# A change to a kernel

A Trainium2 kernel in raw Bass. Each change is traced through the code before it is run; then its result is given, and at the end why.

## The kernel

This version passes the check below. Parts that the changes do not touch are left out, as marked.

~~~python
from contextlib import ExitStack
import concourse.bass as bass
from concourse import mybir
ALU = mybir.AluOpType
ACT = mybir.ActivationFunctionType
F32 = mybir.dt.float32
F32R = mybir.dt.float32r
U32 = mybir.dt.uint32
AX_X = mybir.AxisListType.X
P = 128
HALF = 512
CHUNK = 32
LN_EPS, RMS_EPS = 1e-5, 1e-6
XN_MAX = 60000.0
DT_MIN, DT_MAX = 0.001, 2.0
DECAY_MAX, CUM_DECAY_MAX = 20.0, 80.0
POST = 3
MIX_NORM = 10
MIX_DT, MIX_V, MIX_VS, MIX_GATE = 15, 17, 18, 21
MIX_HEADS = 26
MIX_OUT = 28
PRE_NORM, PRE_ROUTE = 2, 4
def macaron_kernel(nc, x, wpack, gate_w, proj, vecs, rope, out):
    B, N, D = x.shape
    E = gate_w.shape[1]
    F = (wpack.shape[2] - 1) // (2 + 1 / P)
    F = int(round(F))
    FT = F // P
    NT = N // P
    NCH = N // CHUNK
    TOP = 2
    SLOTS = TOP * FT
    PASSES = 2 * B
    PACK = wpack.shape[2]
    B1_AT, W2_AT, B2_AT = F, F + FT, 2 * F + FT
    HBUF = 4
    assert D == P and N == 2 * HALF and PACK == 2 * F + FT + 1
    H = vecs.shape[1] - 4 - 3
    DH = D // H
    with ExitStack() as ctx:
        def sb(name, shape, dt=F32):
            return ctx.enter_context(nc.sbuf_tensor(name, shape, dt))
        def sem(name):
            return ctx.enter_context(nc.semaphore(name))
        hid_ps = ctx.enter_context(nc.psum_tensor("hid_ps", [P, 2, N], F32))
        y_ps = ctx.enter_context(nc.psum_tensor("y_ps", [P, N], F32))
        aux_ps = ctx.enter_context(nc.psum_tensor("aux_ps", [P, N], F32))
# ... lines 48 to 76 left out
        coef = sb("coef", [P, 2, TOP])
# ... lines 78 to 87 left out
        PAD = 3
# ... lines 89 to 91 left out
        silu = sb("silu", [P, N])
# ... lines 93 to 95 left out
        decay = sb("decay", [P, N])
# ... lines 97 to 102 left out
        carry = sb("carry", [P, NCH])
# ... lines 104 to 111 left out
        gated = sb("gated", [P, N])
        def first_of(t):
            return t[:, :].rearrange("p (c t) -> p c t", t=CHUNK)[:, :, 0]
        def last_of(t):
            return t[:, :].rearrange("p (c t) -> p c t", t=CHUNK)[:, :, CHUNK - 1]
# ... lines 117 to 135 left out
        m_stats_step, m_aggr_done, m_pool_step = sem("m_stats_step"), sem("m_aggr_done"), sem("m_pool_step")
        m_h_done, m_norm_done, x_plus_h = sem("m_h_done"), sem("m_norm_done"), sem("x_plus_h")
# ... lines 138 to 141 left out
        decay_sum, decay_done, dstep_done, first_done = (
            sem("decay_sum"), sem("decay_done"), sem("dstep_done"), sem("first_done"))
        cumd_done, ncd_done, small_done = sem("cumd_done"), sem("ncd_done"), sem("small_done")
        alpha_exp, small_exp, alpha_done = sem("alpha_exp"), sem("small_exp"), sem("alpha_done")
        v_up, v_cos, vs_up, v_sin, v_rot, u_ready = (
            sem("v_up"), sem("v_cos"), sem("vs_up"), sem("v_sin"), sem("v_rot"), sem("u_ready"))
        local_done, carry_done, carry_scaled, u_seeded, final_done = (
            sem("local_done"), sem("carry_done"), sem("carry_scaled"), sem("u_seeded"), sem("final_done"))
        gate_up, gate_tanh, heads_up, gated_done, out_up, x_mixed = (
            sem("gate_up"), sem("gate_tanh"), sem("heads_up"), sem("gated_done"), sem("out_up"), sem("x_mixed"))
        PERIOD = 2 * SLOTS
        LAST = PASSES * PERIOD + POST + 2
        def after_pass(step, offset):
            q, r = divmod(step - offset, PERIOD)
            return [q - 1] if r == 0 and 1 <= q <= PASSES else []
        def mixer_at(step, offset):
            return [b for b in after_pass(step, offset) if b < B]
        def before_pass(step, offset):
            q, r = divmod(step - offset, PERIOD)
            return [q + 1] if r == 0 and 0 <= q < PASSES - 1 else []
        def up_at(step):
            return [step // 2] if step % 2 == 0 and step // 2 < PASSES * SLOTS else []
        def down_at(step):
            return [step // 2 - 1] if step % 2 == 1 and 1 <= step // 2 <= PASSES * SLOTS else []
        block = ctx.enter_context(nc.Block())
        @block.sync
        def _(sp):
            def load_x(b):
                sp.dma_start(xt[:, b, :, :], x[b].rearrange("(t p) d -> p t d", p=P)).then_inc(x_in[b], 16)
            def load_experts(q):
                if q >= 2:
                    sp.wait_ge(hid_used, SLOTS * (q - 1))
                    sp.wait_ge(bias2_ready, q - 1)
                sp.wait_ge(index_ready, q + 1)
                src = []
                for k in range(TOP):
                    e = sp.value_load(top_i[0:1, k:k + 1], min_val=0, max_val=E - 1)
                    src.append(wpack[bass.ds(e, 1), :, :].rearrange("e p n -> p (e n)"))
                    sp.dma_start(w_sb[:, q % 2, k, 0:W2_AT], src[k][:, 0:W2_AT]).then_inc(w1_in[q % 2], 16)
                for k in range(TOP):
                    sp.dma_start(w_sb[:, q % 2, k, W2_AT:], src[k][:, W2_AT:]).then_inc(w2_in[q % 2], 16)
            x0 = x[0].rearrange("(t p) d -> p t d", p=P)
            sp.dma_start(xt[:, 0, 0:NT // 2, :], x0[:, 0:NT // 2, :]).then_inc(x_in[0], 16)
            sp.dma_start(gate_sb[:, :], gate_w).then_inc(small_in, 16)
            load_x(1)
            load_experts(0)
            load_x(2)
            load_x(3)
            for step in range(LAST):
                for q in after_pass(step, POST + 1):
                    if q >= B:
                        sp.wait_ge(x_updated, q + 1)
                        sp.dma_start(out[q - B].rearrange("(t p) d -> p t d", p=P),
                                     xt[:, q - B, :, :]).then_inc(out_done, 16)
                for q in before_pass(step, PRE_ROUTE):
                    load_experts(q)
            sp.wait_ge(out_done, 16 * B)
        @block.gpsimd
        def _(pool):
            pool.dma_start(proj_sb[:, :, :], proj.rearrange("p (k n) -> p k n", n=P)).then_inc(proj_in, 16)
            pool.dma_start(rope_sb[:, :, :], rope.rearrange("k p n -> p k n")).then_inc(rope_in, 16)
            nc.gpsimd.memset(ident[:, :], 0.0).then_inc(made_ident, 1)
            pool.wait_ge(made_ident, 1)
            nc.gpsimd.affine_select(out=ident[:, :], in_=ident[:, :], compare_op=ALU.not_equal, fill=1.0,
                                    base=0, pattern=[[-1, P]], channel_multiplier=1).then_inc(made_ident, 1)
            nc.gpsimd.memset(neg_half[:, :, :], -0.5).then_inc(made_const, 1)
            nc.gpsimd.memset(ones[:, :], 1.0).then_inc(made_const, 1)
            nc.gpsimd.memset(xs[:, 0:PAD], 0.0).then_inc(made_const, 1)
            nc.gpsimd.memset(dstep[:, 0:1], 0.0).then_inc(made_const, 1)
            nc.gpsimd.memset(small[:, 1, 0:1], 0.0).then_inc(made_const, 1)
            nc.gpsimd.memset(cum_cap[:, :], CUM_DECAY_MAX).then_inc(made_const, 1)
            def pass_rstd(q):
                pool.wait_ge(f_aggr_done, NT * (q + 1))
                if q:
                    pool.wait_ge(f_norm_done, NT * q)
                nc.gpsimd.tensor_scalar(f_ve[:, :], f_mv[:, :, 1], LN_EPS, None, ALU.add).then_inc(f_var_eps, 1)
                pool.wait_ge(f_var_eps, q + 1)
                nc.gpsimd.tensor_tensor(f_rstd[:, :], f_ve[:, :], neg_half[:, 0, :], ALU.pow).then_inc(f_rstd_done, 1)
            def scale_w2(q):
                pool.wait_ge(w2_in[q % 2], 16 * TOP * (q // 2 + 1))
                pool.wait_ge(coef_ready, TOP * (q + 1))
                for k in range(TOP):
                    w2 = w_sb[:, q % 2, k, W2_AT:W2_AT + F]
                    nc.gpsimd.tensor_scalar(w2, w2, coef[:, q % 2, k:k + 1], None, ALU.mult).then_inc(w2_scaled, 1)
            def mixer_rms(b):
                pool.wait_ge(m_aggr_done, NT * (b + 1))
                if b:
                    pool.wait_ge(m_h_done, NT * b)
                nc.gpsimd.tensor_scalar(m_var[:, 0, :], m_mv[:, :, 1], LN_EPS, None, ALU.add).then_inc(m_pool_step, 1)
                nc.gpsimd.tensor_scalar(m_var[:, 1, :], m_mv[:, :, 1], 1.0 + RMS_EPS, LN_EPS * RMS_EPS,
                                        ALU.mult, ALU.add).then_inc(m_pool_step, 1)
                pool.wait_ge(m_pool_step, 3 * b + 2)
                nc.gpsimd.tensor_tensor(m_inv[:, :, :], m_var[:, :, :], neg_half[:, :, :],
                                        ALU.pow).then_inc(m_pool_step, 1)
            def mixer_residual(b):
                pool.wait_ge(m_h_done, NT * (b + 1))
                xb = xt[:, b, :, :]
                nc.gpsimd.tensor_tensor(xb, xb, m_h[:, :, :], ALU.add).then_inc(x_plus_h, 1)
            pool.wait_ge(made_const, 2)
            pass_rstd(0)
            nc.gpsimd.memset(in_chunk[:, :], 1.0).then_inc(made_const, 1)
            pool.wait_ge(made_const, 7)
            nc.gpsimd.memset(first_of(in_chunk), 0.0).then_inc(made_const, 1)
            scale_w2(0)
            for step in range(LAST):
                for q in before_pass(step, 0):
                    pass_rstd(q)
                for b in mixer_at(step, POST):
                    mixer_rms(b)
                for b in mixer_at(step, POST + 4):
                    mixer_residual(b)
                for q in before_pass(step, PRE_ROUTE + 3):
                    scale_w2(q)
        @block.scalar
        def _(act):
            def turn_z(q):
                act.wait_ge(f_turned, q + 1)
                if q >= 2:
                    act.wait_ge(hid_up, SLOTS * (q - 1))
                if q:
                    act.wait_ge(zwide_ready, q)
                nc.scalar.activation(z_hi[:, q % 2, :], aux_ps[:, :], ACT.Copy,
                                     accum_out=zsum[:, :]).then_inc(zt_ready, 1)
            def top_tanh(q):
                act.wait_ge(diff_ready, q + 1)
                nc.scalar.activation(top_t[:, :], top_d[:, :], ACT.Tanh, scale=0.5 / N).then_inc(tanh_ready, 1)
            def split_w1(q):
                act.wait_ge(w1_in[q % 2], 16 * TOP * (q // 2 + 1))
                if q >= 2:
                    act.wait_ge(hid_up, SLOTS * (q - 1))
                for k in range(TOP):
                    nc.scalar.activation(w1_hi[:, q % 2, k, :], w_sb[:, q % 2, k, 0:F],
                                         ACT.Copy).then_inc(w1_hi_ready, 1)
            def gelu(slot):
                q, t = divmod(slot, SLOTS)
                act.wait_ge(hid_up, slot + 1)
                if slot >= HBUF:
                    act.wait_ge(hid_used, slot - HBUF + 1)
                k, f = divmod(t, FT)
                bias = w_sb[:, q % 2, k, B1_AT + f:B1_AT + f + 1]
                nc.scalar.activation(hid[:, slot % HBUF, :], hid_ps[:, slot % 2, :], ACT.Gelu,
                                     bias=bias).then_inc(hid_ready, 1)
            def pass_out(q):
                act.wait_ge(hid_used, SLOTS * (q + 1))
                act.wait_ge(bias2_ready, q + 1)
                if q:
                    act.wait_ge(y_turned, q)
                nc.scalar.activation(yt[:, :], y_ps[:, :], ACT.Identity,
                                     bias=bias2[:, q % 2, :]).then_inc(yt_ready, 1)
            def mixer_scale(b):
                act.wait_ge(m_turned, b + 1)
                if b:
                    act.wait_ge(conv_step, 4 * b)
                nc.scalar.activation(xs[:, PAD:], aux_ps[:, :], ACT.Copy, scale=norm_scale).then_inc(xs_ready, 1)
            def mixer_silu(b):
                act.wait_ge(conv_step, 4 * (b + 1))
                if b:
                    act.wait_ge(silu_done, b)
                nc.scalar.activation(xc_tanh[:, :], xc[:, :], ACT.Tanh, scale=0.5).then_inc(silu_tanh, 1)
            def mixer_dt(b):
                act.wait_ge(dt_up, b + 1)
                if b:
                    act.wait_ge(dt_done, b)
                nc.scalar.preload_act_table_set("natural_log_exp_and_others")
                nc.scalar.activation(dt_e[:, :], aux_ps[:, :], ACT.Exp, bias=dt_bias).then_inc(dt_exp, 1)
                act.wait_ge(dt_exp, b + 1)
                nc.scalar.activation(dt_raw[:, :], dt_e[:, :], ACT.Ln, bias=1.0).then_inc(dt_ln, 1)
            def mixer_decay(b):
                act.wait_ge(dstep_done, b + 1)
                if b:
                    act.wait_ge(final_done, b)
                nc.scalar.preload_act_table_set("natural_log_exp_and_others")
                nc.scalar.activation(alpha[:, :], dstep[:, :], ACT.Exp).then_inc(alpha_exp, 1)
                act.wait_ge(small_done, b + 1)
                nc.scalar.activation(small_e[:, :, :], small[:, :, :], ACT.Exp).then_inc(small_exp, 1)
            def mixer_gate(b):
                act.wait_ge(gate_up, b + 1)
                if b:
                    act.wait_ge(gated_done, b)
                nc.scalar.activation(gate_t[:, :], aux_ps[:, :], ACT.Tanh, scale=0.5).then_inc(gate_tanh, 1)
            x0 = x[0].rearrange("(t p) d -> p t d", p=P)
            act.dma_start(xt[:, 0, NT // 2:, :], x0[:, NT // 2:, :]).then_inc(x_in_tail, 16)
            act.dma_start(vec_sb[:, :], vecs).then_inc(vecs_in, 16)
            turn_z(0)
            top_tanh(0)
            split_w1(0)
            act.wait_ge(vecs_in, 16)
            act.wait_ge(made_const, 6)
            for step in range(LAST):
                for b in mixer_at(step, MIX_DT - 1):
                    mixer_silu(b)
                for slot in up_at(step):
                    gelu(slot)
                for q in after_pass(step, 1):
                    pass_out(q)
                for q in before_pass(step, PRE_NORM):
                    turn_z(q)
                for q in before_pass(step, PRE_ROUTE):
                    top_tanh(q)
                for q in before_pass(step, PRE_ROUTE + 3):
                    split_w1(q)
                for b in mixer_at(step, MIX_NORM):
                    mixer_scale(b)
                for b in mixer_at(step, MIX_DT):
                    mixer_dt(b)
                for b in mixer_at(step, MIX_V + 3):
                    mixer_decay(b)
                for b in mixer_at(step, MIX_GATE):
                    mixer_gate(b)
        @block.tensor
        def _(pe):
            def up(slot):
                q, t = divmod(slot, SLOTS)
                k, f = divmod(t, FT)
                if f == 0:
                    pe.wait_ge(w1_hi_ready, TOP * q + k + 1)
                    pe.wait_ge(w1_lo_ready, TOP * q + k + 1)
                if t == 0:
                    pe.wait_ge(zt_ready, q + 1)
                    pe.wait_ge(zlo_ready, q + 1)
                if slot >= 2:
                    pe.wait_ge(hid_ready, slot - 1)
                rows = slice(f * P, (f + 1) * P)
                hi, lo = w1_hi[:, q % 2, k, rows], w1_lo[:, q % 2, k, rows]
                for w, z, first, end in ((hi, z_hi, True, False), (hi, z_lo, False, False), (lo, z_hi, False, True)):
                    for h in range(2):
                        cols = slice(h * HALF, (h + 1) * HALF)
                        last = nc.tensor.matmul(hid_ps[:, slot % 2, cols], w, z[:, q % 2, cols],
                                                start=first, stop=end)
                last.then_inc(hid_up, 1)
            def down(slot):
                q, t = divmod(slot, SLOTS)
                k, f = divmod(t, FT)
                pe.wait_ge(hid_ready, slot + 1)
                if t == 0:
                    pe.wait_ge(w2_scaled, TOP * (q + 1))
                    if q:
                        pe.wait_ge(yt_ready, q)
                w2 = w_sb[:, q % 2, k, W2_AT + f * P:W2_AT + (f + 1) * P]
                for h in range(2):
                    cols = slice(h * HALF, (h + 1) * HALF)
                    last = nc.tensor.matmul(y_ps[:, cols], w2, hid[:, slot % HBUF, cols],
                                            start=t == 0, stop=t == SLOTS - 1)
                last.then_inc(hid_used, 1)
            reader = []
            def take_aux(*next_reader):
                if reader:
                    pe.wait_ge(*reader.pop())
                reader.append(next_reader)
            def turn(tiles):
                for t in range(NT):
                    last = nc.tensor.transpose(aux_ps[:, t * P:(t + 1) * P], tiles(t), ident[:, :])
                return last
            def project(w, src):
                for h in range(2):
                    cols = slice(h * HALF, (h + 1) * HALF)
                    last = nc.tensor.matmul(aux_ps[:, cols], w, src[:, cols], start=True, stop=True)
                return last
            def pre_norm(q):
                pe.wait_ge(f_norm_done, NT * (q + 1))
                take_aux(zlo_ready, q + 1)
                turn(lambda t: f_tok[:, t, :]).then_inc(f_turned, 1)
            def pre_route(q):
                pe.wait_ge(zwide_ready, q + 1)
                take_aux(logits_read, q + 1)
                nc.tensor.matmul(aux_ps[:, 0:E], zsum_wide[:, :], gate_sb[:, :],
                                 start=True, stop=True).then_inc(logits_up, 1)
            def post(q):
                pe.wait_ge(yt_ready, q + 1)
                take_aux(x_updated, q + 1)
                turn(lambda t: yt[:, t * P:(t + 1) * P]).then_inc(y_turned, 1)
            def mixer_norm(b):
                pe.wait_ge(m_norm_done, NT * (b + 1))
                take_aux(xs_ready, b + 1)
                turn(lambda t: m_tok[:, t, :]).then_inc(m_turned, 1)
            def mixer_dt(b):
                pe.wait_ge(silu_done, b + 1)
                if b == 0:
                    pe.wait_ge(made_proj, 1)
                take_aux(dt_exp, b + 1)
                project(proj_sb[:, 0, :], silu).then_inc(dt_up, 1)
            def mixer_v(b):
                take_aux(v_cos, b + 1)
                project(proj_sb[:, 1, :], silu).then_inc(v_up, 1)
            def mixer_vs(b):
                take_aux(v_sin, b + 1)
                project(proj_sb[:, 2, :], silu).then_inc(vs_up, 1)
            def mixer_gate(b):
                take_aux(gate_tanh, b + 1)
                project(proj_sb[:, 3, :], silu).then_inc(gate_up, 1)
            def mixer_heads(b):
                pe.wait_ge(final_done, b + 1)
                if b == 0:
                    pe.wait_ge(made_mix, H)
                take_aux(gated_done, b + 1)
                project(mix_sb[:, :, :].rearrange("p m d -> p (m d)"), final).then_inc(heads_up, 1)
            def mixer_out(b):
                pe.wait_ge(gated_done, b + 1)
                take_aux(x_mixed, b + 1)
                for t in range(NT):
                    cols = slice(t * P, (t + 1) * P)
                    last = nc.tensor.matmul(aux_ps[:, cols], gated[:, cols], proj_sb[:, 4, :],
                                            start=True, stop=True)
                last.then_inc(out_up, 1)
            pe.wait_ge(made_ident, 2)
            pre_norm(0)
            pe.wait_ge(small_in, 16)
            pre_route(0)
            for step in range(LAST):
                for slot in up_at(step):
                    up(slot)
                for slot in down_at(step):
                    down(slot)
                for q in after_pass(step, POST):
                    post(q)
                for q in before_pass(step, PRE_NORM):
                    pre_norm(q)
                for q in before_pass(step, PRE_ROUTE):
                    pre_route(q)
                for b in mixer_at(step, MIX_NORM):
                    mixer_norm(b)
                for b in mixer_at(step, MIX_DT):
                    mixer_dt(b)
                for b in mixer_at(step, MIX_V):
                    mixer_v(b)
                for b in mixer_at(step, MIX_VS):
                    mixer_vs(b)
                for b in mixer_at(step, MIX_GATE):
                    mixer_gate(b)
                for b in mixer_at(step, MIX_HEADS):
                    mixer_heads(b)
                for b in mixer_at(step, MIX_OUT):
                    mixer_out(b)
        @block.vector
        def _(dve):
            V = nc.vector
            def pass_stats(q):
                b = q % B
                if q < B:
                    dve.wait_ge(x_in[b], 16)
                else:
                    dve.wait_ge(x_mixed, b + 1)
                if q:
                    dve.wait_ge(f_rstd_done, q)
                for t in range(NT):
                    if q == 0 and t == NT // 2:
                        dve.wait_ge(x_in_tail, 16)
                    V.bn_stats(f_stat[:, t, :], xt[:, b, t, :]).then_inc(f_stats_step, 1)
                for t in range(NT):
                    dve.wait_ge(f_stats_step, NT * q + t + 1)
                    V.bn_aggr(f_mv[:, t, :], f_stat[:, t, :]).then_inc(f_aggr_done, 1)
            def pass_normalise(q):
                dve.wait_ge(f_rstd_done, q + 1)
                if q:
                    dve.wait_ge(f_turned, q)
                dve.wait_ge(f_aggr_done, NT * (q + 1))
                for t in range(NT):
                    V.tensor_scalar(f_tok[:, t, :], xt[:, q % B, t, :], f_mv[:, t, 0:1], f_rstd[:, t:t + 1],
                                    ALU.subtract, ALU.mult).then_inc(f_norm_done, 1)
            def split_z(q):
                if q >= 2:
                    dve.wait_ge(hid_up, SLOTS * (q - 1))
                V.tensor_tensor(z_lo[:, q % 2, :], aux_ps[:, :], z_hi[:, q % 2, :].bitcast(F32),
                                ALU.subtract).then_inc(zlo_ready, 1)
            def split_w1(q):
                if q >= 2:
                    dve.wait_ge(hid_up, SLOTS * (q - 1))
                for k in range(TOP):
                    dve.wait_ge(w1_hi_ready, TOP * q + k + 1)
                    V.tensor_tensor(w1_lo[:, q % 2, k, :], w_sb[:, q % 2, k, 0:F],
                                    w1_hi[:, q % 2, k, :].bitcast(F32), ALU.subtract).then_inc(w1_lo_ready, 1)
            def widen_sum(q):
                dve.wait_ge(zt_ready, q + 1)
                if q:
                    dve.wait_ge(logits_up, q)
                V.tensor_scalar(zsum_wide[:, :], ones[:, :], zsum[:, 0:1], None, ALU.mult).then_inc(zwide_ready, 1)
                split_z(q)
            def route(q):
                dve.wait_ge(logits_up, q + 1)
                V.tensor_copy(logit[:, :], aux_ps[:, 0:E]).then_inc(logits_read, 1)
                dve.wait_ge(logits_read, q + 1)
                V.max(top_v[:, :], logit[:, :]).then_inc(top_ready, 1)
                dve.wait_ge(top_ready, q + 1)
                if q:
                    dve.wait_ge(w2_in[(q - 1) % 2], 16 * TOP * ((q - 1) // 2 + 1))
                V.max_index(top_i[:, :], top_v[:, :], logit[:, :]).then_inc(index_ready, 1)
                if q:
                    dve.wait_ge(tanh_ready, q)
                V.tensor_tensor(top_d[:, :], top_v[:, 0:1], top_v[:, 1:2], ALU.subtract).then_inc(diff_ready, 1)
            def coefficients(q):
                dve.wait_ge(tanh_ready, q + 1)
                for k in range(TOP):
                    V.tensor_scalar(coef[:, q % 2, k:k + 1], top_t[:, :], 0.25 if k == 0 else -0.25, 0.25,
                                    ALU.mult, ALU.add).then_inc(coef_ready, 1)
            def out_bias(q):
                dve.wait_ge(w2_in[q % 2], 16 * TOP * (q // 2 + 1))
                dve.wait_ge(coef_ready, TOP * (q + 1))
                b2 = [w_sb[:, q % 2, k, B2_AT:B2_AT + 1] for k in range(TOP)]
                V.tensor_scalar(bias2a[:, :], b2[0], coef[:, q % 2, 0:1], None, ALU.mult).then_inc(bias2a_ready, 1)
                dve.wait_ge(bias2a_ready, q + 1)
                V.scalar_tensor_tensor(bias2[:, q % 2, :], b2[1], coef[:, q % 2, 1:2], bias2a[:, :],
                                       ALU.mult, ALU.add).then_inc(bias2_ready, 1)
            def update_x(q):
                dve.wait_ge(y_turned, q + 1)
                xb = xt[:, q % B, :, :].rearrange("p t d -> p (t d)")
                V.tensor_tensor(xb, aux_ps[:, :], xb, ALU.add).then_inc(x_updated, 1)
            def mixer_stats(b):
                dve.wait_ge(x_updated, b + 1)
                for t in range(NT):
                    V.bn_stats(m_stat[:, t, :], xt[:, b, t, :]).then_inc(m_stats_step, 1)
                if b:
                    dve.wait_ge(m_pool_step, 3 * b)
                for t in range(NT):
                    dve.wait_ge(m_stats_step, NT * b + t + 1)
                    V.bn_aggr(m_mv[:, t, :], m_stat[:, t, :]).then_inc(m_aggr_done, 1)
            def mixer_normalise(b):
                dve.wait_ge(m_pool_step, 3 * (b + 1))
                dve.wait_ge(m_aggr_done, NT * (b + 1))
                if b:
                    dve.wait_ge(m_turned, b)
                for t in range(NT):
                    V.tensor_scalar(m_tok[:, t, :], xt[:, b, t, :], m_mv[:, t, 0:1], m_inv[:, 1, t:t + 1],
                                    ALU.subtract, ALU.mult).then_inc(m_norm_done, 1)
                if b:
                    dve.wait_ge(x_plus_h, b)
                for t in range(NT):
                    V.tensor_scalar(m_h[:, t, :], xt[:, b, t, :], m_mv[:, t, 0:1], m_inv[:, 0, t:t + 1],
                                    ALU.subtract, ALU.mult).then_inc(m_h_done, 1)
            def mixer_conv(b):
                dve.wait_ge(xs_ready, b + 1)
                V.tensor_scalar(xs[:, PAD:], xs[:, PAD:], XN_MAX, -XN_MAX, ALU.min, ALU.max).then_inc(xs_clipped, 1)
                dve.wait_ge(xs_clipped, b + 1)
                V.tensor_scalar(xc[:, :], xs[:, 0:N], conv_w[:, 0:1], conv_b, ALU.mult, ALU.add).then_inc(conv_step, 1)
                for k in range(1, 4):
                    dve.wait_ge(conv_step, 4 * b + k)
                    V.scalar_tensor_tensor(xc[:, :], xs[:, k:k + N], conv_w[:, k:k + 1], xc[:, :],
                                           ALU.mult, ALU.add).then_inc(conv_step, 1)
            def mixer_silu(b):
                dve.wait_ge(silu_tanh, b + 1)
                if b:
                    dve.wait_ge(gate_up, b)
                V.scalar_tensor_tensor(silu[:, :], xc_tanh[:, :], 1.0, xc[:, :],
                                       ALU.add, ALU.mult).then_inc(silu_done, 1)
            def mixer_decay(b):
                dve.wait_ge(dt_ln, b + 1)
                V.tensor_scalar(dt_t[:, :], dt_raw[:, :], DT_MIN, DT_MAX, ALU.max, ALU.min).then_inc(dt_done, 1)
                dve.wait_ge(dt_done, b + 1)
                V.tensor_tensor_scan(decay[:, :], in_chunk[:, :], dt_t[:, :], 0.0,
                                     ALU.mult, ALU.add).then_inc(decay_sum, 1)
                dve.wait_ge(decay_sum, b + 1)
                V.tensor_scalar(decay[:, :], decay[:, :], DECAY_MAX, None, ALU.min).then_inc(decay_done, 1)
                dve.wait_ge(decay_done, b + 1)
                if b:
                    dve.wait_ge(alpha_exp, b)
                V.tensor_tensor(dstep[:, 1:N], decay[:, 0:N - 1], decay[:, 1:N], ALU.subtract).then_inc(dstep_done, 1)
                if b:
                    dve.wait_ge(small_exp, b)
                V.tensor_scalar(small[:, 0, :], first_of(decay), -1.0, None, ALU.mult).then_inc(first_done, 1)
                V.tensor_tensor_scan(cumd[:, :], last_of(decay), cum_cap[:, :], 0.0,
                                     ALU.add, ALU.min).then_inc(cumd_done, 1)
                dve.wait_ge(cumd_done, b + 1)
                V.tensor_scalar(ncd[:, :], cumd[:, :], cumd[:, 0:1], DECAY_MAX,
                                ALU.subtract, ALU.min).then_inc(ncd_done, 1)
                dve.wait_ge(ncd_done, b + 1)
                V.tensor_tensor(small[:, 1, 1:NCH], ncd[:, 0:NCH - 1], ncd[:, 1:NCH],
                                ALU.subtract).then_inc(small_done, 1)
                dve.wait_ge(v_sin, b + 1)
                V.tensor_tensor(vr[:, :], va[:, :], vb[:, :], ALU.add).then_inc(v_rot, 1)
                dve.wait_ge(v_rot, b + 1)
                V.tensor_tensor(u[:, :], vr[:, :], dt_t[:, :], ALU.mult).then_inc(u_ready, 1)
            def mixer_cos(b):
                dve.wait_ge(v_up, b + 1)
                V.tensor_tensor(va[:, :], aux_ps[:, :], rope_sb[:, 0, :], ALU.mult).then_inc(v_cos, 1)
            def mixer_sin(b):
                dve.wait_ge(vs_up, b + 1)
                V.tensor_tensor(vb[:, :], aux_ps[:, :], rope_sb[:, 1, :], ALU.mult).then_inc(v_sin, 1)
            def mixer_scan(b):
                dve.wait_ge(alpha_exp, b + 1)
                V.memset(first_of(alpha), 0.0).then_inc(alpha_done, 1)
                dve.wait_ge(alpha_done, b + 1)
                dve.wait_ge(u_ready, b + 1)
                V.tensor_tensor_scan(local[:, :], alpha[:, :], u[:, :], 0.0, ALU.mult, ALU.add).then_inc(local_done, 1)
                dve.wait_ge(local_done, b + 1)
                dve.wait_ge(small_exp, b + 1)
                V.tensor_tensor_scan(carry[:, 1:NCH], last_of(local)[:, 0:NCH - 1], small_e[:, 1, 1:NCH], 0.0,
                                     ALU.add, ALU.mult).then_inc(carry_done, 1)
                dve.wait_ge(carry_done, b + 1)
                V.tensor_tensor(carry_p[:, 1:NCH], carry[:, 1:NCH], small_e[:, 0, 1:NCH],
                                ALU.mult).then_inc(carry_scaled, 1)
                dve.wait_ge(carry_scaled, b + 1)
                V.tensor_tensor(first_of(u)[:, 1:NCH], first_of(u)[:, 1:NCH], carry_p[:, 1:NCH],
                                ALU.add).then_inc(u_seeded, 1)
                dve.wait_ge(u_seeded, b + 1)
                if b:
                    dve.wait_ge(heads_up, b)
                V.tensor_tensor_scan(final[:, :], alpha[:, :], u[:, :], 0.0, ALU.mult, ALU.add).then_inc(final_done, 1)
            def mixer_gated(b):
                dve.wait_ge(gate_tanh, b + 1)
                dve.wait_ge(heads_up, b + 1)
                if b:
                    dve.wait_ge(out_up, b)
                V.scalar_tensor_tensor(gated[:, :], gate_t[:, :], 1.0, aux_ps[:, :],
                                       ALU.add, ALU.mult).then_inc(gated_done, 1)
            def mixer_add(b):
                dve.wait_ge(out_up, b + 1)
                dve.wait_ge(x_plus_h, b + 1)
                xb = xt[:, b, :, :].rearrange("p t d -> p (t d)")
                V.tensor_tensor(xb, aux_ps[:, :], xb, ALU.add).then_inc(x_mixed, 1)
            pass_stats(0)
            pass_normalise(0)
            dve.wait_ge(made_const, 2)
            widen_sum(0)
            route(0)
            coefficients(0)
            split_w1(0)
            dve.wait_ge(proj_in, 16)
            flat = proj_sb[:, :, :].rearrange("p k n -> p (k n)")
            V.tensor_scalar(flat, flat, 0.5, None, ALU.mult).then_inc(made_proj, 1)
            dve.wait_ge(made_ident, 2)
            dve.wait_ge(vecs_in, 16)
            V.tensor_reduce(head_eye[:, :], ident[:, :].rearrange("p (h d) -> p d h", d=DH), AX_X,
                            ALU.add).then_inc(made_proj, 1)
            dve.wait_ge(made_proj, 2)
            for m in range(H):
                V.tensor_scalar(mix_sb[:, m, :], head_eye[:, :], mix_col[:, m:m + 1], None,
                                ALU.mult).then_inc(made_mix, 1)
            out_bias(0)
            dve.wait_ge(made_const, 8)
            dve.wait_ge(rope_in, 16)
            for step in range(LAST):
                for q in before_pass(step, 0):
                    pass_stats(q)
                for q in before_pass(step, 1):
                    pass_normalise(q)
                for q in after_pass(step, POST):
                    update_x(q)
                for b in mixer_at(step, POST):
                    mixer_stats(b)
                for q in before_pass(step, PRE_NORM):
                    widen_sum(q)
                for q in before_pass(step, PRE_ROUTE):
                    route(q)
                    coefficients(q)
                for q in before_pass(step, PRE_ROUTE + 3):
                    split_w1(q)
                    out_bias(q)
                for b in mixer_at(step, POST + 2):
                    mixer_normalise(b)
                for b in mixer_at(step, MIX_NORM):
                    mixer_conv(b)
                for b in mixer_at(step, MIX_DT - 1):
                    mixer_silu(b)
                for b in mixer_at(step, MIX_V):
                    mixer_cos(b)
                for b in mixer_at(step, MIX_VS):
                    mixer_sin(b)
                    mixer_decay(b)
                for b in mixer_at(step, MIX_HEADS - 2):
                    mixer_scan(b)
                for b in mixer_at(step, MIX_HEADS):
                    mixer_gated(b)
                for b in mixer_at(step, MIX_OUT):
                    mixer_add(b)
def kernel(L0_attn_x, L0_attn_norm_scale, L0_attn_conv_w, L0_attn_conv_b, L0_attn_in_proj_w, L0_attn_dt_bias,
           L0_attn_head_mix, L0_attn_out_proj_w, L0_ffn_gate_w, L0_ffn_w1, L0_ffn_b1, L0_ffn_w2, L0_ffn_b2):
    import numpy as np
    import concourse.bacc as bacc
    from concourse.bass_utils import run_bass_kernel_spmd
    def arr(a):
        return np.ascontiguousarray(np.asarray(a))
    x = arr(L0_attn_x)
    B, N, D = x.shape
    H = L0_attn_head_mix.shape[0]
    dh = D // H
    E, _, F = L0_ffn_w1.shape
    ft = F // D
    w2 = arr(L0_ffn_w2).reshape(E, ft, D, D).transpose(0, 2, 1, 3).reshape(E, D, F)
    b1 = arr(L0_ffn_b1).reshape(E, ft, D).transpose(0, 2, 1)
    b2 = arr(L0_ffn_b2)[:, :, None]
    wpack = np.concatenate([arr(L0_ffn_w1), b1, w2, b2], axis=2)
    win = arr(L0_attn_in_proj_w)
    swapped = win[:, D:2 * D].reshape(D, H, 2, dh // 2)[:, :, ::-1, :].reshape(D, D)
    proj = np.concatenate([win[:, :2 * D], swapped, win[:, 2 * D:], arr(L0_attn_out_proj_w)], axis=1)
    vecs = np.concatenate([arr(L0_attn_conv_w).reshape(D, -1), arr(L0_attn_conv_b)[:, None],
                           arr(L0_attn_dt_bias)[:, None], arr(L0_attn_norm_scale)[:, None],
                           np.repeat(arr(L0_attn_head_mix), dh, axis=0)], axis=1)
    inv = (1.0 / np.float32(10000.0) ** (np.arange(0, dh, 2, dtype=np.float32) / np.float32(dh))).astype(np.float32)
    ang = (np.arange(N, dtype=np.float32)[None, :] * inv[:, None]).astype(np.float32).astype(np.float64)
    cos, sin = np.cos(ang), np.sin(ang)
    rope = np.stack([np.tile(np.concatenate([cos, cos]), (H, 1)),
                     np.tile(np.concatenate([-sin, sin]), (H, 1))]).astype(np.float32)
    ins = {"x_dram": x, "wpack_dram": wpack, "gate_w_dram": arr(L0_ffn_gate_w), "proj_dram": proj,
           "vecs_dram": vecs, "rope_dram": rope}
    from concourse import mybir as mb
    nc = bacc.Bacc("TRN2", target_bir_lowering=False, num_devices=1)
    aps = []
    for name in list(ins):
        a = ins[name] = np.ascontiguousarray(ins[name])
        aps.append(nc.dram_tensor(name, a.shape, mb.dt.from_np(a.dtype), kind="ExternalInput").ap())
    res = nc.dram_tensor("out_dram", x.shape, mb.dt.float32, kind="ExternalOutput").ap()
    macaron_kernel(nc, *aps, res)
    r = run_bass_kernel_spmd(nc, [ins], core_ids=[0])
    return r.results[0]["out_dram"]
~~~

## The check

Each version is built for the chip and then run in the instruction-level simulator with its race detector on. The run must end, and the outputs must be finite and agree with the reference within bounds. A version can fail by a data race, a semaphore race, a deadlock, NaN or inf, wrong values, a read of memory that it has not written, or a refusal by the build. The simulator fills memory that was never written with NaN and refuses most reads of bytes that still belong to an earlier tile.

## Change 1, to the kernel above

~~~diff
--- before.py
+++ after.py
@@ -14,12 +14,22 @@
 XN_MAX = 60000.0
 DT_MIN, DT_MAX = 0.001, 2.0
 DECAY_MAX, CUM_DECAY_MAX = 20.0, 80.0
-POST = 3
-MIX_NORM = 10
-MIX_DT, MIX_V, MIX_VS, MIX_GATE = 15, 17, 18, 21
-MIX_HEADS = 26
-MIX_OUT = 28
-PRE_NORM, PRE_ROUTE = 2, 4
+TICKS = 4
+BEFORE = {
+    "pe": {"norm": 4, "route": 8},
+    "act": {"turn": 4, "tanh": 8, "split_w1": 14},
+    "dve": {"stats": 0, "normalise": 2, "widen": 4, "split_z": 5, "route": 8, "coef": 9, "split_w1": 14, "bias": 15},
+    "pool": {"rstd": 0, "scale_w2": 14},
+    "sp": {"load": 8},
+}
+AFTER = {
+    "pe": {"turn_y": 6, "norm": 20, "dt": 30, "v": 33, "vs": 36, "gate": 42, "heads": 52, "out": 57},
+    "act": {"out": 2, "scale": 20, "silu": 29, "dt": 30, "decay": 41, "gate": 42},
+    "dve": {"update": 6, "stats": 7, "normalise": 10, "h": 11, "conv": 20, "silu": 29, "cos": 33, "sin": 36,
+            "decay": 37, "carry": 38, "u": 39, "scan": 48, "gated": 53, "add": 57},
+    "pool": {"rms": 7, "residual": 14},
+    "sp": {"store": 8},
+}
 def macaron_kernel(nc, x, wpack, gate_w, proj, vecs, rope, out):
     B, N, D = x.shape
     E = gate_w.shape[1]
@@ -149,20 +159,20 @@
             sem("local_done"), sem("carry_done"), sem("carry_scaled"), sem("u_seeded"), sem("final_done"))
         gate_up, gate_tanh, heads_up, gated_done, out_up, x_mixed = (
             sem("gate_up"), sem("gate_tanh"), sem("heads_up"), sem("gated_done"), sem("out_up"), sem("x_mixed"))
-        PERIOD = 2 * SLOTS
-        LAST = PASSES * PERIOD + POST + 2
-        def after_pass(step, offset):
-            q, r = divmod(step - offset, PERIOD)
+        PERIOD = TICKS * SLOTS
+        LAST = PASSES * PERIOD + max(AFTER[e][k] for e, k in (("pe", "turn_y"), ("dve", "update"), ("sp", "store"))) + 1
+        def after_pass(tick, offset):
+            q, r = divmod(tick - offset, PERIOD)
             return [q - 1] if r == 0 and 1 <= q <= PASSES else []
-        def mixer_at(step, offset):
-            return [b for b in after_pass(step, offset) if b < B]
-        def before_pass(step, offset):
-            q, r = divmod(step - offset, PERIOD)
+        def mixer_at(tick, offset):
+            return [b for b in after_pass(tick, offset) if b < B]
+        def before_pass(tick, offset):
+            q, r = divmod(tick - offset, PERIOD)
             return [q + 1] if r == 0 and 0 <= q < PASSES - 1 else []
-        def up_at(step):
-            return [step // 2] if step % 2 == 0 and step // 2 < PASSES * SLOTS else []
-        def down_at(step):
-            return [step // 2 - 1] if step % 2 == 1 and 1 <= step // 2 <= PASSES * SLOTS else []
+        def up_at(tick):
+            return [tick // TICKS] if tick % TICKS == 0 and tick // TICKS < PASSES * SLOTS else []
+        def down_at(tick):
+            return [tick // TICKS - 1] if tick % TICKS == TICKS // 2 and 1 <= tick // TICKS <= PASSES * SLOTS else []
         block = ctx.enter_context(nc.Block())
         @block.sync
         def _(sp):
@@ -187,13 +197,13 @@
             load_experts(0)
             load_x(2)
             load_x(3)
-            for step in range(LAST):
-                for q in after_pass(step, POST + 1):
+            for tick in range(LAST):
+                for q in after_pass(tick, AFTER["sp"]["store"]):
                     if q >= B:
                         sp.wait_ge(x_updated, q + 1)
                         sp.dma_start(out[q - B].rearrange("(t p) d -> p t d", p=P),
                                      xt[:, q - B, :, :]).then_inc(out_done, 16)
-                for q in before_pass(step, PRE_ROUTE):
+                for q in before_pass(tick, BEFORE["sp"]["load"]):
                     load_experts(q)
             sp.wait_ge(out_done, 16 * B)
         @block.gpsimd
@@ -243,14 +253,15 @@
             pool.wait_ge(made_const, 7)
             nc.gpsimd.memset(first_of(in_chunk), 0.0).then_inc(made_const, 1)
             scale_w2(0)
-            for step in range(LAST):
-                for q in before_pass(step, 0):
+            before, after = BEFORE["pool"], AFTER["pool"]
+            for tick in range(LAST):
+                for q in before_pass(tick, before["rstd"]):
                     pass_rstd(q)
-                for b in mixer_at(step, POST):
+                for b in mixer_at(tick, after["rms"]):
                     mixer_rms(b)
-                for b in mixer_at(step, POST + 4):
+                for b in mixer_at(tick, after["residual"]):
                     mixer_residual(b)
-                for q in before_pass(step, PRE_ROUTE + 3):
+                for q in before_pass(tick, before["scale_w2"]):
                     scale_w2(q)
         @block.scalar
         def _(act):
@@ -327,26 +338,27 @@
             split_w1(0)
             act.wait_ge(vecs_in, 16)
             act.wait_ge(made_const, 6)
-            for step in range(LAST):
-                for b in mixer_at(step, MIX_DT - 1):
+            before, after = BEFORE["act"], AFTER["act"]
+            for tick in range(LAST):
+                for slot in up_at(tick):
+                    gelu(slot)
+                for b in mixer_at(tick, after["silu"]):
                     mixer_silu(b)
-                for slot in up_at(step):
-                    gelu(slot)
-                for q in after_pass(step, 1):
+                for q in after_pass(tick, after["out"]):
                     pass_out(q)
-                for q in before_pass(step, PRE_NORM):
+                for q in before_pass(tick, before["turn"]):
                     turn_z(q)
-                for q in before_pass(step, PRE_ROUTE):
+                for q in before_pass(tick, before["tanh"]):
                     top_tanh(q)
-                for q in before_pass(step, PRE_ROUTE + 3):
+                for q in before_pass(tick, before["split_w1"]):
                     split_w1(q)
-                for b in mixer_at(step, MIX_NORM):
+                for b in mixer_at(tick, after["scale"]):
                     mixer_scale(b)
-                for b in mixer_at(step, MIX_DT):
+                for b in mixer_at(tick, after["dt"]):
                     mixer_dt(b)
-                for b in mixer_at(step, MIX_V + 3):
+                for b in mixer_at(tick, after["decay"]):
                     mixer_decay(b)
-                for b in mixer_at(step, MIX_GATE):
+                for b in mixer_at(tick, after["gate"]):
                     mixer_gate(b)
         @block.tensor
         def _(pe):
@@ -447,30 +459,31 @@
             pre_norm(0)
             pe.wait_ge(small_in, 16)
             pre_route(0)
-            for step in range(LAST):
-                for slot in up_at(step):
+            before, after = BEFORE["pe"], AFTER["pe"]
+            for tick in range(LAST):
+                for slot in up_at(tick):
                     up(slot)
-                for slot in down_at(step):
+                for slot in down_at(tick):
                     down(slot)
-                for q in after_pass(step, POST):
+                for q in after_pass(tick, after["turn_y"]):
                     post(q)
-                for q in before_pass(step, PRE_NORM):
+                for q in before_pass(tick, before["norm"]):
                     pre_norm(q)
-                for q in before_pass(step, PRE_ROUTE):
+                for q in before_pass(tick, before["route"]):
                     pre_route(q)
-                for b in mixer_at(step, MIX_NORM):
+                for b in mixer_at(tick, after["norm"]):
                     mixer_norm(b)
-                for b in mixer_at(step, MIX_DT):
+                for b in mixer_at(tick, after["dt"]):
                     mixer_dt(b)
-                for b in mixer_at(step, MIX_V):
+                for b in mixer_at(tick, after["v"]):
                     mixer_v(b)
-                for b in mixer_at(step, MIX_VS):
+                for b in mixer_at(tick, after["vs"]):
                     mixer_vs(b)
-                for b in mixer_at(step, MIX_GATE):
+                for b in mixer_at(tick, after["gate"]):
                     mixer_gate(b)
-                for b in mixer_at(step, MIX_HEADS):
+                for b in mixer_at(tick, after["heads"]):
                     mixer_heads(b)
-                for b in mixer_at(step, MIX_OUT):
+                for b in mixer_at(tick, after["out"]):
                     mixer_out(b)
         @block.vector
         def _(dve):
@@ -515,7 +528,6 @@
                 if q:
                     dve.wait_ge(logits_up, q)
                 V.tensor_scalar(zsum_wide[:, :], ones[:, :], zsum[:, 0:1], None, ALU.mult).then_inc(zwide_ready, 1)
-                split_z(q)
             def route(q):
                 dve.wait_ge(logits_up, q + 1)
                 V.tensor_copy(logit[:, :], aux_ps[:, 0:E]).then_inc(logits_read, 1)
@@ -551,6 +563,7 @@
                     V.bn_stats(m_stat[:, t, :], xt[:, b, t, :]).then_inc(m_stats_step, 1)
                 if b:
                     dve.wait_ge(m_pool_step, 3 * b)
+                    dve.wait_ge(m_h_done, NT * b)
                 for t in range(NT):
                     dve.wait_ge(m_stats_step, NT * b + t + 1)
                     V.bn_aggr(m_mv[:, t, :], m_stat[:, t, :]).then_inc(m_aggr_done, 1)
@@ -562,6 +575,8 @@
                 for t in range(NT):
                     V.tensor_scalar(m_tok[:, t, :], xt[:, b, t, :], m_mv[:, t, 0:1], m_inv[:, 1, t:t + 1],
                                     ALU.subtract, ALU.mult).then_inc(m_norm_done, 1)
+            def mixer_h(b):
+                dve.wait_ge(m_pool_step, 3 * (b + 1))
                 if b:
                     dve.wait_ge(x_plus_h, b)
                 for t in range(NT):
@@ -594,6 +609,8 @@
                 if b:
                     dve.wait_ge(alpha_exp, b)
                 V.tensor_tensor(dstep[:, 1:N], decay[:, 0:N - 1], decay[:, 1:N], ALU.subtract).then_inc(dstep_done, 1)
+            def mixer_carry_decay(b):
+                dve.wait_ge(decay_done, b + 1)
                 if b:
                     dve.wait_ge(small_exp, b)
                 V.tensor_scalar(small[:, 0, :], first_of(decay), -1.0, None, ALU.mult).then_inc(first_done, 1)
@@ -605,6 +622,7 @@
                 dve.wait_ge(ncd_done, b + 1)
                 V.tensor_tensor(small[:, 1, 1:NCH], ncd[:, 0:NCH - 1], ncd[:, 1:NCH],
                                 ALU.subtract).then_inc(small_done, 1)
+            def mixer_input(b):
                 dve.wait_ge(v_sin, b + 1)
                 V.tensor_tensor(vr[:, :], va[:, :], vb[:, :], ALU.add).then_inc(v_rot, 1)
                 dve.wait_ge(v_rot, b + 1)
@@ -651,6 +669,7 @@
             pass_normalise(0)
             dve.wait_ge(made_const, 2)
             widen_sum(0)
+            split_z(0)
             route(0)
             coefficients(0)
             split_w1(0)
@@ -668,39 +687,51 @@
             out_bias(0)
             dve.wait_ge(made_const, 8)
             dve.wait_ge(rope_in, 16)
-            for step in range(LAST):
-                for q in before_pass(step, 0):
+            before, after = BEFORE["dve"], AFTER["dve"]
+            for tick in range(LAST):
+                for q in before_pass(tick, before["stats"]):
                     pass_stats(q)
-                for q in before_pass(step, 1):
+                for q in before_pass(tick, before["normalise"]):
                     pass_normalise(q)
-                for q in after_pass(step, POST):
+                for q in after_pass(tick, after["update"]):
                     update_x(q)
-                for b in mixer_at(step, POST):
+                for b in mixer_at(tick, after["stats"]):
                     mixer_stats(b)
-                for q in before_pass(step, PRE_NORM):
+                for q in before_pass(tick, before["widen"]):
                     widen_sum(q)
-                for q in before_pass(step, PRE_ROUTE):
+                for q in before_pass(tick, before["split_z"]):
+                    split_z(q)
+                for q in before_pass(tick, before["route"]):
                     route(q)
+                for q in before_pass(tick, before["coef"]):
                     coefficients(q)
-                for q in before_pass(step, PRE_ROUTE + 3):
+                for q in before_pass(tick, before["split_w1"]):
                     split_w1(q)
+                for q in before_pass(tick, before["bias"]):
                     out_bias(q)
-                for b in mixer_at(step, POST + 2):
+                for b in mixer_at(tick, after["normalise"]):
                     mixer_normalise(b)
-                for b in mixer_at(step, MIX_NORM):
+                for b in mixer_at(tick, after["h"]):
+                    mixer_h(b)
+                for b in mixer_at(tick, after["conv"]):
                     mixer_conv(b)
-                for b in mixer_at(step, MIX_DT - 1):
+                for b in mixer_at(tick, after["silu"]):
                     mixer_silu(b)
-                for b in mixer_at(step, MIX_V):
+                for b in mixer_at(tick, after["cos"]):
                     mixer_cos(b)
-                for b in mixer_at(step, MIX_VS):
+                for b in mixer_at(tick, after["sin"]):
                     mixer_sin(b)
+                for b in mixer_at(tick, after["decay"]):
                     mixer_decay(b)
-                for b in mixer_at(step, MIX_HEADS - 2):
+                for b in mixer_at(tick, after["carry"]):
+                    mixer_carry_decay(b)
+                for b in mixer_at(tick, after["u"]):
+                    mixer_input(b)
+                for b in mixer_at(tick, after["scan"]):
                     mixer_scan(b)
-                for b in mixer_at(step, MIX_HEADS):
+                for b in mixer_at(tick, after["gated"]):
                     mixer_gated(b)
-                for b in mixer_at(step, MIX_OUT):
+                for b in mixer_at(tick, after["add"]):
                     mixer_add(b)
 def kernel(L0_attn_x, L0_attn_norm_scale, L0_attn_conv_w, L0_attn_conv_b, L0_attn_in_proj_w, L0_attn_dt_bias,
            L0_attn_head_mix, L0_attn_out_proj_w, L0_ffn_gate_w, L0_ffn_w1, L0_ffn_b1, L0_ffn_w2, L0_ffn_b2):
~~~

### Trace

**Step 1. The diff in order.**
- Constants: the step offsets become tick tables BEFORE and AFTER per engine, and TICKS = 4.
- Scheduling helpers: PERIOD = TICKS * SLOTS, a new LAST, `up_at` on tick % 4 == 0, `down_at` on tick % 4 == 2.
- SP loop: store at 8, load at 8.
- Pool loop: rstd 0, rms 7, residual 14, scale_w2 14.
- ACT loop: new offsets, and gelu placed before mixer_silu.
- PE loop: new offsets for the users of `aux_ps`.
- DVE `widen_sum`: loses `split_z(q)`, which now has tick 5 of its own.
- `mixer_stats`: an added wait on m_h_done before m_mv is rewritten.
- `mixer_normalise`: split, with `mixer_h` at 11.
- `mixer_decay`: split into decay 37, carry 38, u 39.
- DVE prologue: `split_z(0)` added after `widen_sum(0)`.
- DVE loop: new offsets.

**Step 2. Sizes.** `load_x(1)`, `load_x(2)`, `load_x(3)` and the x0 loads give B = 4, so PASSES = 8. The assert gives N = 1024, so NT = 8. F is not printed. The earlier schedule bounds it: x_mixed for b = 0 was issued at old step P + 28, and `pass_stats(4)` on the same DVE queue, at step 3P, waits for it. That needs 28 < 2P with P = 4·FT, so FT is at least 4. From above, a rough sum of the buffers named outside F is near 150 KiB. w_sb, w1_hi and w1_lo add about 32 KiB at F = 512 and about 64 KiB at F = 1024; the latter would exceed the roughly 208 KiB that the Trainium skill calls usable on its SBUF page. FT = 4 (F = 4D) is the natural value, though the declarations are left out. Then SLOTS = 8 and PERIOD = 32 ticks.

**Step 3. Do up, gelu and down still run in a workable order?** up(s) is at tick 4s, gelu(s) at 4s, down(s) at 4s + 6. up(s) waits hid_ready >= s - 1, supplied by gelu(s-2) at tick 4s - 8. gelu(4) at tick 16 waits hid_used >= 1, supplied by down(0) at tick 6. The last slot, 63, has down at tick 258; LAST = 256 + 8 + 1 = 265 covers it, as well as post at 262 and the store at 264. pass_out(0) at tick 34 waits hid_used >= 8; down(7) sits at PE tick 34 and waits only for gelu(7) at tick 28. No cycle there.

**Step 4. Is the split of mixer_normalise safe?** `mixer_h(b)` reads m_mv and m_inv at tick 11, after `mixer_normalise` waited m_aggr_done on the same queue at tick 10. m_mv is rewritten only after `dve.wait_ge(m_h_done, NT * b)`. m_inv is rewritten by Pool after `pool.wait_ge(m_h_done, NT * b)`. The residual waits m_h_done NT*(b+1), and the next `mixer_h` waits x_plus_h. These lines close it.

**Step 5. Is the split of mixer_decay safe?** `mixer_carry_decay` waits decay_done b+1, and `mixer_input` waits v_sin b+1; dt_t was already awaited through dt_done. Both stay behind mixer_decay on the queue. ACT decay at tick 41 needs dstep_done (37) and small_done (38), both earlier in DVE order. No unordered read appears.

**Step 6. Does the separated split_z still see its data?** It carries only `dve.wait_ge(hid_up, ...)` of its own, while z_hi comes from ACT under zt_ready. `widen_sum(q)`, one tick earlier on DVE, waits zt_ready >= q + 1 before anything later issues. `aux_ps` is protected because PE's next taker waits zlo_ready q + 1, registered by `take_aux(zlo_ready, q + 1)`. The data is safe; the question becomes who is next to take `aux_ps`, and what stands between widen and split_z on DVE.

**Step 7. Order of aux_ps takers, modulo 32.** pre_norm 4, post 6, pre_route 8, mixer_norm 20, dt 30, v 33 = 1, vs 36 = 4, gate 42 = 10, heads 52 = 20, out 57 = 25. The pair vs and pre_norm fall on one tick. `before_pass(68, 4)`: 64 / 32 = 2, so pre_norm(3). `after_pass(68, 36)`: 32 / 32 = 1, so mixer_vs(0). PE's loop places pre_norm before mixer_vs within a tick.

**Step 8. Tick 68 by hand.**
- PE: `pre_norm(3)` waits v_cos >= 1, met by mixer_cos(0) at DVE tick 65, then transposes and raises f_turned to 4. `mixer_vs(0)` calls `take_aux(v_sin, b + 1)`, which pops the previous reader and waits zlo_ready >= 4. vs_up is still 0.
- ACT: `turn_z(3)` raises zt_ready to 4.
- DVE: `widen_sum(3)` completes. The split_z list is empty at tick 68, since before["split_z"] = 5 puts split_z(3) at tick 69. Later in the same tick `mixer_sin(0)` runs, because after["sin"] = 36: `dve.wait_ge(vs_up, b + 1)` waits vs_up >= 1.

vs_up needs PE past zlo_ready >= 4; the fourth zlo_ready increment belongs to split_z(3), which sits behind that very wait on DVE. Prior zlo_ready increments are split_z(0), (1), (2), total 3. Neither side can move. Before the change split_z was inside widen_sum and so ran ahead of mixer_sin in the shared step.

**Step 9. Does anything stop the kernel before tick 68?** pre_norm(1) at tick 4 and pre_norm(2) at tick 36 have no vs beside them, and split_z follows at 5 and 37. post(0) at 38 then waits zlo_ready 3, already issued on DVE at 37, before update_x at 38. pre_route(2) at 40 waits x_updated 1. mixer_norm(0) at 52, xs by ACT at 52, conv at 52, silu at 61, dt at 62, v at 65: each producer is issued before its waiter. load_experts(2) at tick 40 waits hid_used 8 (PE tick 34) and bias2_ready 1 (prologue). Nothing earlier fails.

**Step 10. Weighing.** The cycle between `mixer_sin(0)`, `mixer_vs(0)` and `split_z(3)` is met on every schedule when PERIOD is 32. The remaining doubt is F: with FT = 5 or 6, vs and pre_norm would not share a tick. The forecast is a deadlock at tick 68, with DVE held on vs_up and PE on zlo_ready.

Verdict before the run: it deadlocks (chance of passing: 5 in 100).

### Result

The version deadlocked.

~~~text
DeadlockException: Deadlock detected!
simulate(): machine quiescent with 25 timeline(s) still parked — deadlock:
  core 0 I-1162: parked on SemWait { wait: SyncWait { sync_type: semaphore, id: 134, ant_name: Some("zlo_ready"), wait_mode: sem_ge_imm, wait_value: Some(4), wait_reg: None }, receive_overhead_ns: 29 }
  core 0 I-180: parked on SemWait { wait: SyncWait { sync_type: semaphore, id: 130, ant_name: Some("index_ready"), wait_mode: sem_ge_imm, wait_value: Some(4), wait_reg: None }, receive_overhead_ns: 0 }
  core 0 I-2240: parked on SemWait { wait: SyncWait { sync_type: semaphore, id: 174, ant_name: Some("vs_up"), wait_mode: sem_ge_imm, wait_value: Some(1), wait_reg: None }, receive_overhead_ns: 7 }
[cut]
~~~

## Trying a fix

Step 8 found this fault. I-1162, parked on zlo_ready for 4, is the wait in PE's `mixer_vs(0)`; I-2240, on vs_up for 1, is DVE's `mixer_sin(0)`; I-180, on index_ready for 4, is SP's `load_experts(3)` downstream. `split_z(3)` must precede `mixer_sin(0)`, so its tick becomes 4.

~~~diff
--- before.py
+++ after.py
@@ -19,5 +19,5 @@
     "pe": {"norm": 4, "route": 8},
     "act": {"turn": 4, "tanh": 8, "split_w1": 14},
-    "dve": {"stats": 0, "normalise": 2, "widen": 4, "split_z": 5, "route": 8, "coef": 9, "split_w1": 14, "bias": 15},
+    "dve": {"stats": 0, "normalise": 2, "widen": 4, "split_z": 4, "route": 8, "coef": 9, "split_w1": 14, "bias": 15},
     "pool": {"rstd": 0, "scale_w2": 14},
     "sp": {"load": 8},
~~~

At tick 68 the DVE loop now issues `widen_sum(3)`, `split_z(3)`, then `mixer_sin(0)`, so zlo_ready reaches 4 before vs_up is awaited. The other shared tick, 84, puts `mixer_norm(1)` before `mixer_heads(0)`; ACT frees `aux_ps` through xs_ready, and DVE's `gated` comes at 85. Later users of `aux_ps` agree in order. No space or count changes. The residual risk is a race in the split stages that the deadlock hid. Chance of passing: 90 in 100.

The patched version passed the check.

The run bears out that `"split_z": 4` cures the cycle, and that no race or second deadlock was behind it; the patched version was not run on a chip. It gives up the separate tick for `split_z`, though the function stays split from `widen_sum`. "The other shared tick, 84" is one of several: both pairs recur every 32 ticks, as at 100 and 116. Moving PE's vs and DVE's sin to 37 looks sufficient by the code, but was not run.

## Why change 1 failed

Each engine's queue is in order, so the increment that frees `aux_ps` has to be issued before its engine waits for the next writer of `aux_ps`. The rule comes from `take_aux`, which makes every taker wait for the previous taker's reader. In the passing kernel `PRE_NORM` and `MIX_VS` also shared a step modulo the period, but `split_z` inside `widen_sum` ran before `mixer_sin`.

A chip would hang too (not run): the code's waits cannot be met, and the Trainium skill's page on hangs names unsatisfiable semaphore waits.

The trace in hindsight. The forecast of a deadlock was right. Step 8 decided it, on the collision found in Step 7. Step 2 rested on left-out declarations, taking FT = 4 as "the natural value"; Step 10 kept that doubt. The result settles it: vs of batch 0 falls on PERIOD + 36 and pre_norm(3) on 2 * PERIOD + 4, which are equal only for PERIOD = 32, and the parked value 4 names q = 3. The message also bears out Step 9's claim that nothing stops the kernel earlier.

To carry over. When a reschedule splits a function that several in-order engines share through a one-buffer hand-over, reduce all offsets modulo the period to find the order of the buffer's writers. For each writer and the one after it, check that the engine that reads the first issues that read before it waits for the second. Writers on a shared tick are the first place to look, but a reader placed some ticks after its writer can fall behind the next wait without a shared tick.
